# A change to a kernel

A Trainium2 kernel in raw Bass. Each change is traced through the code before it is run; then its result is given, and at the end why.

## The inputs

From the reference program:

~~~python
kernel_name = 'mk_adj_preln_d1_adj_r2_95023a'
_drawn_inputs = setup_inputs
def setup_inputs(seed: int=0):
    np.random.seed(seed)
    _w = jnp.asarray
    def _rec_inputs():
        import jax
        import jax.numpy as jnp
        _gk = jax.random.key(seed)
        x = -1.394e-06 + 0.9999 * jax.random.normal(jax.random.fold_in(_gk, 1), (4096, 256), jnp.float32)
        _a = jax.random.bernoulli(jax.random.fold_in(_gk, 2), 0.000976562, (4096, 4096))
        _a = jnp.logical_or(_a, jnp.swapaxes(_a, -1, -2))
        _a = jnp.logical_or(_a, jnp.eye(4096, dtype=bool))
        adj = _a
        return (x, adj)
    x, adj = _rec_inputs()
    def _L0_gnn_setup():
        import jax, jax.numpy as jnp
        import numpy as np
        import math
        N = 4096
        D_IN = 256
        LOCAL_D = 256
        GLOBAL_D = 256
        key = jax.random.key(seed)
        ks = jax.random.split(key, 16)
        s = 1.0 / math.sqrt(D_IN)
        adj = jax.random.bernoulli(ks[0], 0.01, (N, N))
        adj = adj | jnp.eye(N, dtype=bool)
        return {'adj_matrix': adj, 'x': jax.random.normal(ks[1], (N, D_IN), jnp.float32), 'masked_x': jax.random.normal(ks[2], (N, D_IN), jnp.float32), 'Wlq': jax.random.normal(ks[3], (D_IN, LOCAL_D), jnp.float32) * s, 'Wlk': jax.random.normal(ks[4], (D_IN, LOCAL_D), jnp.float32) * s, 'Wlv': jax.random.normal(ks[5], (D_IN, D_IN), jnp.float32) * s, 'blv': jax.random.normal(ks[6], (D_IN,), jnp.float32) * 0.01, 'Wgq': jax.random.normal(ks[7], (D_IN, GLOBAL_D), jnp.float32) * s, 'Wgk': jax.random.normal(ks[8], (D_IN, GLOBAL_D), jnp.float32) * s, 'Wgv': jax.random.normal(ks[9], (D_IN, D_IN), jnp.float32) * s, 'bgv': jax.random.normal(ks[10], (D_IN,), jnp.float32) * 0.01, 'Wes': jax.random.normal(ks[11], (D_IN, 1), jnp.float32) * s, 'Wev': jax.random.normal(ks[12], (D_IN, D_IN), jnp.float32) * s, 'bev': jax.random.normal(ks[13], (D_IN,), jnp.float32) * 0.01}
    _L0_gnn_all = _L0_gnn_setup()
    _L0_gnn_in = {k: v for k, v in _L0_gnn_all.items() if k in ('masked_x', 'Wlq', 'Wlk', 'Wlv', 'blv', 'Wgq', 'Wgk', 'Wgv', 'bgv', 'Wes', 'Wev', 'bev')}
    del _L0_gnn_all
    return {'x': x, 'adj': adj, 'L0_gnn_masked_x': _L0_gnn_in['masked_x'], 'L0_gnn_Wlq': _L0_gnn_in['Wlq'], 'L0_gnn_Wlk': _L0_gnn_in['Wlk'], 'L0_gnn_Wlv': _L0_gnn_in['Wlv'], 'L0_gnn_blv': _L0_gnn_in['blv'], 'L0_gnn_Wgq': _L0_gnn_in['Wgq'], 'L0_gnn_Wgk': _L0_gnn_in['Wgk'], 'L0_gnn_Wgv': _L0_gnn_in['Wgv'], 'L0_gnn_bgv': _L0_gnn_in['bgv'], 'L0_gnn_Wes': _L0_gnn_in['Wes'], 'L0_gnn_Wev': _L0_gnn_in['Wev'], 'L0_gnn_bev': _L0_gnn_in['bev']}
def setup_inputs(seed=0):
    import zlib
    import numpy as np
    out = dict(_drawn_inputs(seed))
    spreads = {}
    factors = {'L0_gnn_blv': 8.0,
     'L0_gnn_Wgq': 4.893,
     'L0_gnn_Wgk': 5.133,
     'L0_gnn_Wgv': 2.667,
     'L0_gnn_bgv': 8.0,
     'L0_gnn_bev': 64.0}
    for name, (base, spread) in spreads.items():
        noise = np.random.default_rng([zlib.crc32(name.encode()), seed]).standard_normal(out[name].shape)
        drawn = base * np.exp(spread * noise) if base else spread * noise
        out[name] = jnp.asarray(drawn.astype(out[name].dtype))
    for name, factor in factors.items():
        out[name] = (out[name] * factor).astype(out[name].dtype)
    return out
~~~

## The kernel

This version passes the check below. Parts that the changes do not touch are left out, as marked.

~~~python
from contextlib import ExitStack
import concourse.bass as bass
from concourse import mybir
P = 128
F32, F16, U8, I32 = mybir.dt.float32, mybir.dt.float16, mybir.dt.uint8, mybir.dt.int32
ALU, ACT = mybir.AluOpType, mybir.ActivationFunctionType
AX_X = mybir.AxisListType.X
BLOCK = 512
CPB = BLOCK // P
GROUP = 2 * BLOCK
CPG = GROUP // P
H_SCALE = 2.0 ** 10
Q_TOP = 2.0 ** 12
W_SCALE = 2.0 ** 14
V_SCALE = 2.0 ** 10
LN_P_SCALE = 10.397207708399179
EPS = 1e-5
MASKED = 1e9
TINY = 1e-18
def build(nc, x, adj, mxT, mx, WlqT, WlkT, Wlv, blv, WgqT, WgkT, Wgv, bgv, Wes, Wev, bev, out):
    N, D = x.shape
    T = N // P
    NB = N // BLOCK
    NG = N // GROUP
    DC = D // P
    NP = T // 2
    NPER = NP * NG
    PC = 12
    QH = 3
# ... lines 30 to 37 left out
    SCALE = float(D) ** -0.5
    x_groups = x.rearrange("(g j p) d -> g p j d", p=P, j=CPB)
# ... lines 40 to 44 left out
    with ExitStack() as ctx:
# ... lines 46 to 54 left out
        ps_u = psum("ps_u", [P, 2, 2 * D])
        ps_q = psum("ps_q", [P, 2, 2 * D])
        ps_mean = ps_u[:, 0, 0:DC]
        ps_gstep = ps_u[:, 0, 8:8 + DC]
        ps_side = ps_u[:, 0, 16:24].rearrange("p (n t a) -> p n t a", n=2, t=2)
        ps_gv = ps_u[:, 0, D:2 * D]
        ps_xrow = ps_gv
        ps_pro = ps_u[:, 1]
        ps_norm = ps_x[:, 0, D:D + 1]
        hT = sb("hT", [P, T, 2 * DC, P], F16)
        hW = sb("hW", [P, NG, 3, 2, BLOCK], F16)
        v_rows = sb("v_rows", [P, T, 2 * D], F16)
        h_rows = v_rows
        s32 = sb("s32", [P, NS, 2, GROUP])
        xg = s32[:, 3:5].rearrange("p s t k -> p (s t k)").rearrange("p (g j d) -> p g j d", g=XG, j=CPB)
        p_base = sb("p_base", [P, 2 * GROUP])
        p_hl = p_base[:, :].bitcast(F16).rearrange("p (u a k) -> p u a k", u=2, a=2)
        h32 = p_base[:, :].rearrange("p (g j d) -> p g j d", g=2, j=CPB)
# ... lines 73 to 86 left out
        mge = sb("mge", [P, DC, D + 2])
        m_sb = mge[:, :, 0:D]
# ... lines 89 to 92 left out
        mxT_q = sb("mxT_q", [P, 2, DC, P])
        mxT_f = sb("mxT_f", [P, 2, DC, P])
# ... lines 95 to 100 left out
        ident = xm[:, 1, 0, 0:P]
# ... lines 102 to 117 left out
        xbar_bc = m_base[:, D:2 * D].rearrange("p (c d) -> p c d", c=DC)
# ... lines 119 to 137 left out
        cq = sb("cq", [P, 2, 2])
        invc = sb("invc", [P, 4, 2])
        big = sb("big", [P, 2, 2, 2])
# ... lines 141 to 168 left out
        s_hT = [sem(f"s_hT{i}") for i in range(NB)]
# ... lines 170 to 185 left out
        s_mps, s_m = sem("s_mps"), sem("s_m")
# ... lines 187 to 189 left out
        s_xbar, s_xrow, s_gk, s_gstep, s_gev, s_side, s_sidec, s_ges = (
            sem(n) for n in ("s_xbar", "s_xrow", "s_gk", "s_gstep", "s_gev", "s_side", "s_sidec", "s_ges"))
        s_q, s_rowscale, s_cq, s_invc, s_big, s_gsc = (
            sem(n) for n in ("s_q", "s_rowscale", "s_cq", "s_invc", "s_big", "s_gsc"))
        s_qf, s_qs, s_qhi, s_qlo = (sem(n) for n in ("s_qf", "s_qs", "s_qhi", "s_qlo"))
        s_t1, s_t2, s_t4, s_t3, s_tw = (sem(n) for n in ("s_t1", "s_t2", "s_t4", "s_t3", "s_tw"))
        s_t3sum, s_t3hi, s_eye = (sem(n) for n in ("s_t3sum", "s_t3hi", "s_eye"))
# ... lines 197 to 211 left out
        def plain(g, c, b, hl):
            return hT[:, (2 * g + b) * CPB:(2 * g + b + 1) * CPB, hl * DC + c, :]
# ... lines 214 to 217 left out
            return 16 * (count // size + 1)
        def wino(p):
# ... lines 220 to 231 stand in the diff
        WARM_2 = 6
        def rows_done(g):
# ... lines 234 to 240 left out
        def turn_q_bank(t):
            return (ps_u[:, 1, 0:D], ps_x[:, 1, 0:D])[t]
        def turn_keys(g, i, hl):
            k = g * CPB + 2 * i
# ... lines 245 to 249 left out
        def v_bank(n):
            return (ps_u[:, 1], ps_q[:, 1], ps_q[:, 0])[n % 3]
# ... lines 252 to 271 left out
        def _(sp):
            def load_x(g):
                if g >= XG:
                    sp.wait_ge(s_h, CPB * (g - XG + 1))
                    sp.wait_ge(s_bn, CPB * (g - XG + 1))
# ... lines 277 to 280 left out
            def transpose_h(g):
# ... lines 282 to 290 left out
                sp.dma_start_transpose(
                    hT[:, g * CPB:(g + 1) * CPB].rearrange("p k c q -> p (k c) q"),
                    h_rows[:, g * CPB:(g + 1) * CPB].rearrange("p k d -> p (k d)")).then_inc(s_hT[g], 16)
# ... lines 294 to 322 left out
            def load_adj(p):
                if p >= 2:
                    sp.wait_ge(s_bias, 2 * (p - 1))
                n, g = p // NG, p % NG
                sp.dma_start(adj8[:, p % 2], adj_pairs[n][:, :, g * GROUP:(g + 1) * GROUP]).then_inc(s_adj[p % 2], 16)
            def load_mxT_q(n):
                if n == 1:
                    sp.dma_start(mxT_f[:, :, :, :], mxT_pairs[n]).then_inc(s_mxq1, 16)
                    return
                if n >= 2:
                    sp.wait_ge(s_q, n)
                    sp.wait_ge(s_side, 1)
                sp.dma_start(mxT_q[:, :, :, :], mxT_pairs[n]).then_inc(s_mxq, 16)
            def load_mxT_f(n):
                sp.wait_ge(s_side, 1)
                if n >= 1:
                    sp.wait_ge(s_e, n)
                sp.dma_start(mxT_f[:, :, :, :], mxT_pairs[n]).then_inc(s_mxf, 16)
# ... lines 341 to 375 left out
            load_mxT_q(0)
            load_mxT_q(1)
# ... lines 378 to 394 stand in the diff
                if g == 6:
                    sp.dma_start(wgv_sb, cols(Wgv)).then_inc(s_wgv, 16)
                    with nc.allow_non_contiguous_dma(reason="a column of 256 words"):
                        sp.dma_start(mge[:, :, D + 1:D + 2], cols(Wes)).then_inc(s_wgv, 16)
            transpose_q(1)
            load_adj(4)
            for dst, src in ((blv_b, blv), (bev_b, bev), (bgv_b, bgv)):
                sp.dma_start(dst[:, :], src.partition_broadcast(P)).then_inc(s_bc, 16)
            sp.dma_start(wev_sb[:, :, :], cols(Wev)).then_inc(s_wev, 16)
            load_mxT_q(2)
            for p in range(4, NPER + LAG_E + 1):
                if p + 1 < NPER:
                    load_adj(p + 1)
# ... lines 408 to 439 left out
        def _(pool):
            nc.gpsimd.memset(ones16[:, :], 1.0).then_inc(s_const, 1)
            nc.gpsimd.memset(ones32[:, :], 1.0).then_inc(s_const, 1)
            nc.gpsimd.memset(eps_sb[:, :], EPS / H_SCALE ** 2).then_inc(s_const, 1)
# ... lines 444 to 452 stand in the diff
                        k = g * CPB + 2 * i
                        nc.gpsimd.tensor_copy(h_rows[:, k:k + 2, 0:D], h32[:, g % 2, 2 * i:2 * i + 2]).then_inc(s_hhi, 1)
# ... lines 455 to 458 left out
                pool.wait_ge(s_h, CPB * (g + 1))
                nc.gpsimd.tensor_copy(h_rows[:, g * CPB:(g + 1) * CPB, 0:D], h32[:, g % 2]).then_inc(s_hhi, 1)
                pool.wait_ge(s_hhi, rows_done(g))
                nc.gpsimd.tensor_tensor(h_rows[:, g * CPB:(g + 1) * CPB, D:2 * D], h32[:, g % 2],
                                        h_rows[:, g * CPB:(g + 1) * CPB, 0:D], ALU.subtract).then_inc(s_hlo, 1)
# ... lines 464 to 470 left out
            def split(src, hi, lo, done):
                pool.wait_ge(s_tw, step[0])
                nc.gpsimd.tensor_copy(hi, src).then_inc(s_tw, 1)
                step[0] += 1
                pool.wait_ge(s_tw, step[0])
                nc.gpsimd.tensor_tensor(lo, src, hi, ALU.subtract).then_inc(done, 1)
# ... lines 477 to 533 left out
            def mask_bias_first(u):
                pool.wait_ge(s_bias, 1)
                nc.gpsimd.tensor_scalar(bias[:, u].rearrange("p b k -> p (b k)"), adj8[:, 0, u], big[:, 0, 0, u:u + 1],
# ... lines 537 to 543 stand in the diff
            keys_t2(0)
            keys_t4(0)
# ... lines 546 to 574 left out
        def _(act):
            def h_deviation(g, i=0):
                b = g % XG
                tiles = slice(2 * i, 2 * i + 2) if g == 0 else slice(0, CPB)
                act.wait_ge(s_mv, CPB * g + tiles.stop)
                if g == 0 and i == 0:
                    act.wait_ge(s_const, 3)
                if g >= XG:
                    act.wait_ge(s_rs, stat_step(g - XG, 1))
                nc.scalar.activation(sd[:, b, tiles], mv[:, b, tiles, 1], ACT.Sqrt, bias=eps_sb[:, 0:1],
                                     scale=1.0 / H_SCALE ** 2).then_inc(s_sd, 1)
            def h_apply(g, i=0):
                b = g % XG
                act.wait_ge(s_nb, stat_step(g, i))
                if g >= 2:
                    act.wait_ge(s_hlo, rows_done(g - 2))
                if 2 <= g < TP + 2:
                    act.wait_ge(s_tr, 2 * (g - 1))
                for j in range(2 * i, 2 * i + 2) if g in (0, 2) else range(CPB):
                    nc.scalar.activation(h32[:, g % 2, j], xg[:, b, j], ACT.Relu, bias=nb_h[:, b, j:j + 1],
                                         scale=rs_h[:, b, j:j + 1]).then_inc(s_h, 1)
# ... lines 596 to 599 left out
            def q_first(t):
                act.wait_ge(*((s_cq, 1) if t else (s_cq0, 1)))
                at = (A11, A21)[t]
                nc.scalar.activation(f32q[:, at:at + 2], ps_q[:, t, 0:D].rearrange("p (c d) -> p c d", c=DC), ACT.Copy,
                                     scale=cq[:, 0, t:t + 1]).then_inc(s_qf, 1)
            def q_turn_high(t):
                act.wait_ge(s_qtr, t + 1)
                at = (A11, A21)[t]
                nc.scalar.activation(qT[:, 0, at:at + 2], turn_q_bank(t).rearrange("p (c q) -> p c q", c=DC),
                                     ACT.Copy).then_inc(s_qthi, 1)
# ... lines 610 to 614 left out
            def v_high(n):
                act.wait_ge(s_vp, n + 1)
                nc.scalar.activation(v_rows[:, 2 * n:2 * n + 2, 0:D],
                                     v_bank(n).rearrange("p (k d) -> p k d", k=2), ACT.Copy,
                                     scale=V_SCALE / (H_SCALE * W_SCALE)).then_inc(s_vhi, 1)
            def q_scale(n):
                act.wait_ge(s_cq, n + 1)
                act.wait_ge(s_gsc, n + 1)
                if n >= 2:
                    act.wait_ge(s_qlo, n - 1)
                for t, at in ((1, A21), (0, A11)):
                    rows = f32q[:, 4 + at:6 + at] if n == 1 else ps_q[:, t, 0:D].rearrange("p (c d) -> p c d", c=DC)
                    scale = cqs[:, t:t + 1] if n >= QH else cq[:, n % 2, t:t + 1]
                    nc.scalar.activation(f32q[:, at:at + 2], rows, ACT.Copy, scale=scale).then_inc(s_qf, 1)
# ... lines 629 to 636 left out
            def mx_high(n):
# ... lines 638 to 642 left out
                nc.scalar.activation(mx_hl[:, :, 0], mx_rows, ACT.Copy).then_inc(s_mhi, 1)
            def q_high(n):
                if n >= 2:
                    act.wait_ge(s_qT[(n - 1) % 2], q_ready(n - 1))
                if NG * n >= PC:
                    act.wait_ge(s_qs, 4 * (n - PC // NG + 1))
                    nc.scalar.activation(q_hl[:, 0], f32q[:, 1:8], ACT.Copy).then_inc(s_qhi, 1)
                else:
                    act.wait_ge(s_qf, 2 * n + 3)
                    nc.scalar.activation(q4[:, 0], f32q[:, 0:4], ACT.Copy).then_inc(s_qhi, 1)
            q4 = q_hl[:, :, :, :].rearrange("p a f d -> p (a f d)")[:, 0:8 * P].rearrange("p (a f d) -> p a f d", a=2, d=P)
            def mask_bias(u):
                p, t = u // 2, u % 2
                n = p // NG
                if t == 0:
                    act.wait_ge(s_adj[p % 2], ring(p, 2))
                    act.wait_ge(s_big, 2 * n + 2)
                if u == 2:
                    act.wait_ge(s_bias, 2)
                if u >= NBI:
                    v = u - NBI
                    if v % 2 == 0:
                        act.wait_ge(s_o11, v // 2 + 1)
                        act.wait_ge(s_o12, v // 2 + 1)
                    else:
                        act.wait_ge(s_o21, v // 2 + 1)
                        act.wait_ge(s_o22, v // 2 + 1)
                nc.scalar.activation(bias[:, u % NBI].rearrange("p b k -> p (b k)"), adj8[:, p % 2, t], ACT.Identity,
                                     bias=big[:, n % 2, 1, t:t + 1], scale=big[:, n % 2, 0, t:t + 1]
                                     ).then_inc(s_bias, 1)
            def exp_unit(u):
                p, t = u // 2, u % 2
                n, g = p // NG, p % NG
                if u % (2 * NG) == 0:
                    act.wait_ge(s_negm, n + 1)
                    if n == 0:
                        act.wait_ge(s_hlo, rows_done(NB - 1))
                    else:
                        act.wait_ge(s_w, n - 1)
                nc.scalar.activation(s32[:, p % NS, t], s32[:, p % NS, t], ACT.Exp, bias=negm[:, n % 2, t:t + 1],
                                     scale=invc[:, n % 4, t:t + 1], accum_out=psums[:, n % 2, t, g:g + 1]
# ... lines 684 to 688 left out
            def p_high(u):
# ... lines 690 to 703 left out
                nc.scalar.activation(p_rows(u)[:, 0], s32[:, p % NS, t], ACT.Copy).then_inc(s_phi, 1)
            def keys_t3_high(g):
                act.wait_ge(s_t3sum, g + 1)
                nc.scalar.activation(plain(g, 0, 1, 0), ps_q[:, g % 2].rearrange("p (j q) -> p j q", q=P), ACT.Copy
                                     ).then_inc(s_t3hi, 1)
# ... lines 709 to 717 stand in the diff
            h_apply(0, 1)
            q_first(1)
            turn_high(0, 0)
            q_turn_high(0)
# ... lines 722 to 769 stand in the diff
                n = (p + 3) // NG
# ... lines 771 to 782 stand in the diff
                    p_high(u)
                    if u % (2 * NG) == 0:
                        side_exp((p - LAG_E) // NG)
                if p % NG == 2 and 2 <= n < NP:
                    q_high(n)
# ... lines 788 to 799 left out
                if p + 1 < NPER:
                    mask_bias(2 * p + 2)
                if p % NG == 1 and 2 <= n < NP:
                    q_scale(n)
        @block.tensor
        def _(pe):
            def split_product(n, weight, width):
                for t in range(2):
                    first = True
                    for x_half, w_half in ((1, 0), (0, 1), (0, 0)):
                        for c in range(DC):
                            last = nc.tensor.matmul(ps_q[:, t, 0:width], mx_home(n)[:, t, x_half, c], weight[:, w_half, c],
                                                    start=first, stop=x_half + w_half == 0 and c == DC - 1)
                            first = False
                return last
            def project(n, width):
# ... lines 816 to 827 left out
                if n == 2:
                    pe.wait_ge(s_vlo, T // 2 - 1)
                    pe.wait_ge(s_gev, 4)
# ... lines 831 to 835 left out
                    split_product(n, m_hl, width).then_inc(s_q, 1)
                    return
# ... lines 838 to 843 stand in the diff
                    if n == 0 and t == 0:
                        last.then_inc(s_qfirst, 1)
                last.then_inc(s_q, 1)
            def turn_half(g, i):
                pe.wait_ge(s_h, CPB * g + 2 * i + 2)
                bank = turn_bank(g, i)
                for j in range(2):
                    for c in range(DC):
                        last = nc.tensor.matmul(bank[:, (j * DC + c) * P:(j * DC + c + 1) * P],
                                                h32[:, g % 2, 2 * i + j, c * P:(c + 1) * P], ident, start=True, stop=True)
                last.then_inc(s_tr, 1)
            def turn_q(t):
                pe.wait_ge(s_qf, t + 1)
                at = (A11, A21)[t]
                for c in range(DC):
# ... lines 859 to 873 stand in the diff
                return qT[:, n % 2, hl * 4 + f]
            def product(bank, n, g, f, keys, start, stop):
# ... lines 876 to 975 left out
            def keys_t3_sum(g):
# ... lines 977 to 980 left out
                for k, (c, hl) in enumerate(((1, 0), (1, 1), (0, 0), (0, 1))):
                    last = nc.tensor.matmul(ps_q[:, g % 2, :], eye16[:, 1 - c], plain(g, c, 1, hl), start=k == 0,
                                            stop=k == 3)
                last.then_inc(s_t3sum, 1)
            def es_values(n):
# ... lines 986 to 1000 left out
                for t in range(2):
                    for c in range(DC):
                        last = nc.tensor.matmul(ps_q[:, t, 0:D], mxT_f[:, t, c], wev_sb[:, c], start=c == 0,
                                                stop=c == DC - 1)
                last.then_inc(s_e, 1)
            def es_values_end():
                pe.wait_ge(s_o12, NPER)
                for t in range(2):
                    first = True
                    for x_half, w_half in ((1, 0), (0, 1), (0, 0)):
                        for c in range(DC):
                            last = nc.tensor.matmul(ps_v[:, t * D:(t + 1) * D], mx_home(NP - 1)[:, t, x_half, c],
# ... lines 1013 to 1015 left out
                last.then_inc(s_e, 1)
            def v_product(n):
                if n == 0:
                    pe.wait_ge(s_wlo, 1)
                if n >= 3:
                    pe.wait_ge(s_vlo, n - 2)
                k = n // 2
                pe.wait_ge(*keys_ready(k))
                bank = v_bank(n)
                for j in range(2):
                    first = True
                    for h_half, w_half in ((1, 0), (0, 1), (0, 0)):
                        for c in range(DC):
                            last = nc.tensor.matmul(bank[:, j * D:(j + 1) * D], hT[:, 2 * n + j, h_half * DC + c],
                                                    w_hl[:, w_half, c], start=first,
                                                    stop=h_half + w_half == 0 and c == DC - 1)
                            first = False
                last.then_inc(s_vp, 1)
            def mean_columns(g):
                pe.wait_ge(s_hhi, rows_done(g))
                pe.wait_ge(s_hlo, rows_done(g))
                if g == 0:
                    pe.wait_ge(s_qf, 3)
                for kc in range(g * CPB, (g + 1) * CPB):
                    for c in range(DC):
                        for hl in range(2):
                            at = hl * D + c * P
                            last = nc.tensor.matmul(ps_mean[:, c:c + 1], h_rows[:, kc, at:at + P], ones16[:, 0:1],
                                                    start=kc + c + hl == 0, stop=kc == T - 1 and hl == 1,
                                                    skip_group_check=True)
                if g == NB - 1:
                    last.then_inc(s_xbar, 1)
            def weight_product(left, right):
                for ic in range(DC):
# ... lines 1050 to 1056 stand in the diff
            pe.wait_ge(s_const, 2)
# ... lines 1058 to 1064 stand in the diff
            turn_q(0)
            turn_half(0, 1)
            turn_q(1)
            project(1, D)
# ... lines 1069 to 1074 stand in the diff
                    turn_half(1, 0)
                    turn_half(1, 1)
                    pe.wait_ge(s_wtop, 1)
                    nc.tensor.matmul(ps_norm, ones32[:, :], w_top[:, :], start=True, stop=True).then_inc(s_wsum, 1)
                    mean_columns(0)
# ... lines 1080 to 1096 stand in the diff
            for ic in range(DC):
                for c in range(DC):
# ... lines 1099 to 1105 stand in the diff
            for p in range(4, NPER + LAG_V + 1):
                es = p % NG == 3 and 0 <= (p - 11) // NG < NP - 2
                if p < PC:
                    for t in range(2):
                        for b in range(2):
                            if p == PC - 2 and t:
# ... lines 1112 to 1119 stand in the diff
                    old = p - 1
                    if p < NPER:
# ... lines 1122 to 1153 left out
                if p == 6:
                    pe.wait_ge(s_nrm, 2)
                    pe.wait_ge(s_vlo, T // 2)
                    nc.tensor.matmul(ps_u[:, 1, 0:2], ones32[:, :], nrm[:, :], start=True, stop=True).then_inc(s_nsum, 1)
                n = p // NG + 1
                if p % NG == 0 and 2 <= n < NP:
                    project(n, D + 2)
        @block.vector
# ... lines 1162 to 1168 stand in the diff
                    dve.wait_ge(s_x[b], 16 * (g // XG + 1))
                for j in tiles:
                    nc.vector.bn_stats(st6[:, b, j], xg[:, b, j]).then_inc(s_bn, 1)
                for j in tiles:
                    dve.wait_ge(s_bn, CPB * g + j + 1)
                    nc.vector.bn_aggr(mv[:, b, j], st6[:, b, j]).then_inc(s_mv, 1)
            def h_scales(g, i=0):
                b = g % XG
                tiles = slice(2 * i, 2 * i + 2) if g == 0 else slice(0, CPB)
                dve.wait_ge(s_sd, stat_step(g, i))
                if g >= XG:
                    dve.wait_ge(s_h, CPB * (g - XG + 1))
                nc.vector.reciprocal(rs_h[:, b, tiles], sd[:, b, tiles]).then_inc(s_rs, 1)
                dve.wait_ge(s_rs, stat_step(g, i))
                dve.wait_ge(s_mv, CPB * g + tiles.stop)
                nc.vector.scalar_tensor_tensor(nb_h[:, b, tiles], mv[:, b, tiles, 0], -1.0, rs_h[:, b, tiles], ALU.mult,
                                               ALU.mult).then_inc(s_nb, 1)
# ... lines 1186 to 1189 left out
            def q_first(t):
# ... lines 1191 to 1194 left out
                nc.vector.tensor_scalar(rclamp[:, t:t + 1], rmax[:, t:t + 1], TINY, 2.0 / Q_TOP, ALU.max, ALU.mult
# ... lines 1196 to 1208 left out
            def q_rows(n):
                k = scale_steps(n)
                dve.wait_ge(s_q, n + 1)
                rows = ps_q[:, :, 0:D]
                if n == 1:
                    dve.wait_ge(s_qf, 3)
                    rows = f32q[:, 4:8].rearrange("p (t c) d -> p t (c d)", t=2)
                nc.vector.tensor_reduce(rmax[:, ::-1] if n == 1 else rmax[:, :], rows, AX_X, ALU.max,
                                        apply_absolute_value=True).then_inc(s_rowscale, 1)
                if n >= QH:
                    dve.wait_ge(s_mu, n - QH + 1)
                    nc.vector.tensor_tensor(gs_es[:, n % 4], ps_q[:, :, D:D + 2],
                                            mu[:, n % 4, :, 0:1].broadcast_to([P, 2, 2]), ALU.mult).then_inc(s_gsc, 1)
                elif n == 2:
                    nc.vector.tensor_copy(gs_es[:, n % 4], ps_q[:, :, D:D + 2]).then_inc(s_gsc, 1)
                else:
                    dve.sem_inc(s_gsc, 1)
                dve.wait_ge(s_rowscale, k + 1)
                if n >= QH:
                    nc.vector.tensor_tensor(rtrue[:, :], rmax[:, :], mu[:, n % 4, :, 0], ALU.mult).then_inc(s_rowscale, 1)
                    k += 1
                    dve.wait_ge(s_rowscale, k + 1)
                rows_top = rtrue if n >= QH else rmax
                nc.vector.tensor_scalar(rclamp[:, :], rows_top[:, :], TINY, 2.0 / Q_TOP, ALU.max, ALU.mult
                                        ).then_inc(s_rowscale, 1)
                dve.wait_ge(s_rowscale, k + 2)
                nc.vector.tensor_scalar(cq[:, n % 2].bitcast(I32), rclamp[:, :].bitcast(I32), 0x7F800000, 0x7F800000,
                                        ALU.bitwise_and, ALU.bitwise_xor).then_inc(s_rowscale if n >= QH else s_cq, 1)
                if n >= QH:
                    dve.wait_ge(s_rowscale, k + 3)
                    nc.vector.tensor_tensor(cqs[:, :], cq[:, n % 2], mu[:, n % 4, :, 0], ALU.mult).then_inc(s_cq, 1)
                nc.vector.tensor_scalar(rpow[:, :].bitcast(I32), rclamp[:, :].bitcast(I32), 0x7F800000, None,
                                        ALU.bitwise_and).then_inc(s_rowscale, 1)
            def q_row_scales(n):
                dve.wait_ge(s_rowscale, scale_steps(n + 1))
                nc.vector.tensor_scalar(invc[:, n % 4], rpow[:, :], 0.5 / H_SCALE, None, ALU.mult).then_inc(s_invc, 1)
# ... lines 1245 to 1251 stand in the diff
                    side_top(n)
            def weight_tops():
                dve.wait_ge(s_gev, 4)
                dve.wait_ge(s_wgv, 32)
                nc.vector.tensor_reduce(nrm[:, 0:1], mge[:, :, :].rearrange("p c d -> p (c d)"), AX_X, ALU.max,
# ... lines 1257 to 1260 left out
            def weight_scales():
                dve.wait_ge(s_nsum, 1)
                nc.vector.tensor_scalar(ncl[:, :], ps_u[:, 1, 0:2], TINY, 2.0 ** -13, ALU.max, ALU.mult).then_inc(s_ncl, 1)
# ... lines 1264 to 1269 left out
                nc.vector.tensor_scalar(unw[:, :], npow[:, :], 0.25, None, ALU.mult).then_inc(s_unw, 1)
            def weights_low():
                dve.wait_ge(s_mwhi, 1)
                nc.vector.scalar_tensor_tensor(m_hl[:, 1], mge[:, :, :], nscale[:, 0:1], m_hl[:, 0], ALU.mult, ALU.subtract
                                               ).then_inc(s_mwlo, 1)
            def wev_low():
                dve.wait_ge(s_wvhi, 1)
                nc.vector.scalar_tensor_tensor(wev_hl[:, 1], wev_sb[:, :, :], nscale[:, 1:2], wev_hl[:, 0], ALU.mult,
                                               ALU.subtract).then_inc(s_wvlo, 1)
            def mx_scale(n):
# ... lines 1280 to 1283 left out
                nc.vector.tensor_scalar(mcl[:, :], mmax[:, :], TINY, 2.0 ** -13, ALU.max, ALU.mult).then_inc(s_mcl, 1)
# ... lines 1285 to 1394 left out
            def local_rows(n):
# ... lines 1396 to 1401 left out
                for t in range(2):
                    dve.wait_ge(s_c2, 2 * n + t + 1)
                    nc.vector.scalar_tensor_tensor(t_rows(n)[:, t], ps_u[:, n % 2, t * D:(t + 1) * D], r_u[:, t:t + 1],
                                                   r12[:, t], ALU.mult, ALU.add).then_inc(s_c1, 1)
# ... lines 1406 to 1409 left out
            def es_rows(n):
# ... lines 1411 to 1413 left out
                for t in range(2):
                    dve.wait_ge(s_r, 4 * n + 2 * t + 2)
                    scale = wes[:, t:t + 1] if n >= QH else w3[:, t, 1:2]
# ... lines 1417 to 1426 left out
            def v_low(n):
                dve.wait_ge(s_vhi, n + 1)
                nc.vector.scalar_tensor_tensor(
                    v_rows[:, 2 * n:2 * n + 2, D:2 * D], v_bank(n).rearrange("p (k d) -> p k d", k=2),
                    V_SCALE / (H_SCALE * W_SCALE), v_rows[:, 2 * n:2 * n + 2, 0:D], ALU.mult, ALU.subtract
                    ).then_inc(s_vlo, 1)
# ... lines 1433 to 1436 left out
            def w_scales():
                dve.wait_ge(s_wsum, 1)
                nc.vector.tensor_scalar(w_cl[:, :], ps_norm, TINY, 2.0 ** -13, ALU.max, ALU.mult).then_inc(s_wcl, 1)
# ... lines 1440 to 1444 left out
            def w_low():
                dve.wait_ge(s_whi, 1)
                nc.vector.scalar_tensor_tensor(w_hl[:, 1], wlv_sb, w_scale[:, 0:1], w_hl[:, 0], ALU.mult, ALU.subtract
                                               ).then_inc(s_wlo, 1)
                dve.wait_ge(s_wcl, 2)
                nc.vector.tensor_scalar(v_unit[:, :], w_pow[:, :], W_SCALE / 2 / V_SCALE, None, ALU.mult
                                        ).then_inc(s_vunit, 1)
            def out_pair(k):
                if k % 2 == 0:
                    out11(k // 2)
                    out21(k // 2)
                else:
                    out12(k // 2)
                    out22(k // 2)
            h_stats(0, 0)
            h_scales(0, 0)
            h_stats(0, 1)
            q_first(0)
            h_scales(0, 1)
            q_first(1)
            h_stats(1)
# ... lines 1466 to 1468 left out
            h_scales(1)
            q_turn_low(1)
            h_stats(2)
# ... lines 1472 to 1524 stand in the diff
                    dve.wait_ge(s_gstep, 2)
                    for k in range(2):
                        nc.vector.tensor_copy(gs_es[:, k], ps_side[:, k]).then_inc(s_sidec, 1)
                    dve.wait_ge(s_bc, 48)
                    nc.vector.tensor_tensor(gv_b[:, :], ps_gv, bgv_b[:, :], ALU.add).then_inc(s_gev, 1)
# ... lines 1530 to 1532 left out
                if p == 7:
                    dve.wait_ge(s_gev, 5)
                    nc.vector.tensor_tensor(gv_b[:, :], gv_b[:, :], blv_b[:, :], ALU.subtract).then_inc(s_gev, 1)
                    nc.vector.tensor_tensor(bev_b[:, :], bev_b[:, :], blv_b[:, :], ALU.subtract).then_inc(s_gev, 1)
# ... lines 1537 to 1542 left out
                if p < PC:
                    if p == 4:
                        row_max(0)
                    if low and u:
# ... lines 1547 to 1559 stand in the diff
                        q_rows(m)
# ... lines 1561 to 1569 stand in the diff
                        keys_t3_low(1)
                    if project:
                        q_row_scales(m)
# ... lines 1573 to 1660 left out
def kernel(x, adj, L0_gnn_masked_x, L0_gnn_Wlq, L0_gnn_Wlk, L0_gnn_Wlv, L0_gnn_blv, L0_gnn_Wgq, L0_gnn_Wgk,
# ... lines 1662 to 1666 left out
    N, D = mx.shape
# ... lines 1668 to 1691 left out
~~~

## The check

Each version is built for the chip and then run in the instruction-level simulator with its race detector on. The run must end, and the outputs must be finite and agree with the reference within bounds. A version can fail by a data race, a semaphore race, a deadlock, NaN or inf, wrong values, a read of memory that it has not written, or a refusal by the build. The simulator fills memory that was never written with NaN and refuses most reads of bytes that still belong to an earlier tile.

## Change 1, to the kernel above

~~~diff
--- before.py
+++ after.py
@@ -220,12 +220,8 @@
             return PC <= p < NPER
         def low_on_dve(u):
             return u // 2 + LAG_E < PC - 2
-        V_AT = {2: (0, 1, 2), 3: (3, 4), 4: (5,), 5: (6, 7), 6: (8,), 7: (9, 10), 8: (11, 12), 9: (13, 14, 15)}
-        V_OUT_AT = {4: (0, 1, 2), 5: (3, 4), 6: (5, 6, 7), 7: (8,)}
-        BIAS_AT = {4: (2, 3), 5: (4,), 6: (5,), 7: (6,)}
-        OUT_AT = {5: (2,), 6: (3,), 7: (4,)}
-        X_AT = {1: (4, 5), 2: (6,), 4: (7,)}
-        Q1_AT = 7
+        V_AT = {2: (0, 1, 2), 3: (3, 4), 4: (5, 6), 5: (7, 8), 6: (9, 10), 7: (11, 12)}
+        X_AT = {1: (4, 5), 2: (6, 7)}
         HALVES = 3
         TP = 2
         WARM = 8
@@ -378,17 +374,17 @@
             load_x(1)
             sp.dma_start(wlv_sb, cols(Wlv)).then_inc(s_wlv, 16)
             load_x(2)
+            load_adj(0)
             load_x(3)
-            load_adj(0)
             for g in range(NB):
                 if g >= TP:
                     transpose_h(g)
                 if g == 1:
                     load_adj(1)
-                if g in (4, 5):
-                    load_adj(g - 2)
                 for k in X_AT.get(g, ()):
                     load_x(k)
+                if g in (3, 4):
+                    load_adj(g - 1)
                 if g == 5:
                     for dst, src in ((wgq_t, WgqT), (wgk_t, WgkT)):
                         sp.dma_start(dst, cols(src)).then_inc(s_wg, 16)
@@ -444,9 +440,15 @@
             pool.wait_ge(s_const, 2)
             nc.gpsimd.affine_select(ident, ones32[:, :], pattern=[[-1, P]], compare_op=ALU.is_equal, fill=0.0, base=0,
                                     channel_multiplier=1).then_inc(s_const, 1)
+            def big_first():
+                for i, sign in enumerate((1.0, -1.0)):
+                    nc.gpsimd.tensor_scalar(big[:, 0, i], cq[:, 0], sign * MASKED * H_SCALE, None, ALU.mult
+                                            ).then_inc(s_big, 1)
             def h_low(g):
                 if g < HALVES:
                     for i in range(2):
+                        if g == 0 and i == 1:
+                            big_first()
                         pool.wait_ge(s_h, CPB * g + 2 * i + 2)
                         if g == 0:
                             pool.wait_ge(s_cq, 1)
@@ -537,7 +539,7 @@
                                         big[:, 0, 1, u:u + 1], ALU.mult, ALU.add).then_inc(s_bias, 1)
             for g in range(NB):
                 h_low(g)
-                if g == 2:
+                if g == 0:
                     mask_bias_first(1)
             q_low(1)
             keys_t1(0)
@@ -709,9 +711,9 @@
             act.dma_start(wk_t, WlkT.rearrange("(c p) d -> p c d", p=P)).then_inc(s_wqk, 16)
             act.dma_start(xg[:, 0, 2:4], x_groups[0][:, 2:4]).then_inc(s_x[0], 16)
             h_deviation(0, 0)
-            act.wait_ge(s_mps, 1)
-            nc.scalar.activation(m_sb, ps_pro.rearrange("p (c d) -> p c d", c=DC), ACT.Copy,
-                                 scale=SCALE).then_inc(s_m, 1)
+            for c in range(DC):
+                act.wait_ge(s_mps, c + 1)
+                nc.scalar.activation(m_sb[:, c], ps_pro[:, c * D:(c + 1) * D], ACT.Copy, scale=SCALE).then_inc(s_m, 1)
             h_apply(0, 0)
             h_deviation(0, 1)
             q_first(0)
@@ -722,48 +724,53 @@
             h_deviation(1)
             turn_high(0, 1)
             q_turn_high(1)
+            mask_bias(0)
             h_apply(1)
             h_deviation(2)
             q_keep()
             turn_high(1, 0)
             turn_high(1, 1)
             h_apply(2, 0)
-            h_apply(2, 1)
             act.wait_ge(s_wscale, 1)
             nc.scalar.activation(w_hl[:, 0], wlv_sb, ACT.Copy, scale=w_scale[:, 0:1]).then_inc(s_whi, 1)
+            h_apply(2, 1)
             h_deviation(3)
-            mask_bias(0)
             h_apply(3)
             h_deviation(4)
-            for g in range(4, NB):
-                h_apply(g)
-                if g == 4:
-                    for n in V_OUT_AT[g]:
-                        v_high(n)
-                if 4 < g < NB - 1:
-                    h_deviation(g + 1)
-                if g == 5:
-                    for n in V_OUT_AT[g]:
-                        v_high(n)
-                for u in BIAS_AT.get(g, ()):
-                    mask_bias(u)
-                if g == 4:
-                    h_deviation(g + 1)
-                if g == Q1_AT:
-                    q_scale(1)
-                    q_high(1)
-                if g >= 6:
-                    for n in V_OUT_AT[g]:
-                        v_high(n)
+            v_high(0)
+            h_apply(4)
+            v_high(1)
+            v_high(2)
+            h_deviation(5)
+            mask_bias(2)
+            h_apply(5)
+            mask_bias(3)
+            v_high(3)
+            v_high(4)
+            h_deviation(6)
+            h_apply(6)
+            mask_bias(4)
+            v_high(5)
+            h_deviation(7)
+            h_apply(7)
+            v_high(6)
+            mask_bias(5)
+            q_scale(1)
+            q_high(1)
             act.wait_ge(s_const, 4)
             for k in range(2):
                 nc.scalar.activation(eye16[:, k], ident, ACT.Copy, scale=1.0 - 2.0 * k).then_inc(s_eye, 1)
+            v_high(7)
+            v_high(8)
+            mask_bias(6)
+            v_high(9)
+            v_high(10)
             mask_bias(7)
-            for n in V_AT[NB - 1]:
-                v_high(n)
-            for n in V_AT[NB]:
-                v_high(n)
+            v_high(11)
+            v_high(12)
             mask_bias(8)
+            v_high(13)
+            v_high(14)
             for p in range(4, NPER + LAG_E):
                 if p < NPER:
                     mask_bias(2 * p + 1)
@@ -771,12 +778,9 @@
                 u = 2 * (p - LAG_E)
                 live = 0 <= u < 2 * NPER
                 if p == 4:
-                    for k in V_AT[9][0:2]:
-                        v_high(k)
+                    v_high(T // 2 - 1)
                     exp_unit(0)
                     p_high(0)
-                    for k in V_AT[9][2:6]:
-                        v_high(k)
                     side_exp(0)
                 if live and u:
                     exp_unit(u)
@@ -838,6 +842,8 @@
                 src = mxT_f if n == 1 else mxT_q
                 for t in range(2):
                     for c in range(DC):
+                        if n == 0 and t == 0:
+                            pe.wait_ge(s_m, c + 1)
                         bank = ps_u[:, 0, t * D:(t + 1) * D] if n == 1 else ps_q[:, t, 0:width]
                         last = nc.tensor.matmul(bank, src[:, t, c], mge[:, c, 0:width], start=c == 0,
                                                 stop=c == DC - 1)
@@ -859,15 +865,16 @@
                     last = nc.tensor.matmul(turn_q_bank(t)[:, c * P:(c + 1) * P], f32q[:, at + c], ident, start=True,
                                             stop=True)
                 last.then_inc(s_qtr, 1)
-            def side_scores():
+            def side_scores(n):
                 pe.wait_ge(s_gev, 4)
                 pe.wait_ge(s_wgv, 32)
-                for n, src in ((0, mxT_q), (1, mxT_f)):
-                    for t in range(2):
-                        for c in range(DC):
-                            last = nc.tensor.matmul(ps_side[:, n, t], src[:, t, c], mge[:, c, D:D + 2], start=c == 0,
-                                                    stop=c == DC - 1)
-                last.then_inc(s_side, 1)
+                src = (mxT_q, mxT_f)[n]
+                for t in range(2):
+                    for c in range(DC):
+                        last = nc.tensor.matmul(ps_side[:, n, t], src[:, t, c], mge[:, c, D:D + 2], start=c == 0,
+                                                stop=c == DC - 1)
+                if n:
+                    last.then_inc(s_side, 1)
             def q_form(n, f, hl):
                 if NG * n >= PC:
                     return qT[:, n % 2, hl * 7 + f - 1]
@@ -1050,7 +1057,7 @@
                     for c in range(DC):
                         last = nc.tensor.matmul(ps_pro[:, ic * D:(ic + 1) * D], left[:, c, ic * P:(ic + 1) * P],
                                                 right[:, c], start=c == 0, stop=c == DC - 1)
-                last.then_inc(s_mps, 1)
+                    last.then_inc(s_mps, 1)
             def keep_busy(count):
                 for _ in range(count):
                     nc.tensor.matmul(ps_w[:, 0:P], ones32[:, :], ones32[:, :], start=True, stop=True)
@@ -1058,7 +1065,6 @@
             keep_busy(WARM)
             pe.wait_ge(s_wqk, 32)
             weight_product(wq_t, wk_t)
-            pe.wait_ge(s_m, 1)
             project(0, D)
             pe.wait_ge(s_const, 4)
             turn_half(0, 0)
@@ -1069,6 +1075,8 @@
             for b in range(1, NB):
                 if b > TP:
                     mean_columns(b - 1)
+                if b == NB - 1:
+                    mean_columns(b)
                 for t in range(2):
                     classic((b - 1) // 2, t, (b - 1) % 2)
                 if b == 1:
@@ -1080,17 +1088,13 @@
                 if b == TP:
                     mean_columns(b - 1)
                 if b == NB - 1:
-                    v_product(V_AT[b][0])
-                    mean_columns(b)
-                for n in V_AT.get(b, ())[b == NB - 1:]:
+                    pe.wait_ge(s_eye, 2)
+                    pe.wait_ge(s_gev, 3)
+                    for c in range(DC):
+                        last = nc.tensor.matmul(ps_xrow[:, c * P:(c + 1) * P], xbar_bc[:, c], ident, start=True, stop=True)
+                    last.then_inc(s_xrow, 1)
+                for n in V_AT.get(b, ()):
                     v_product(n)
-            pe.wait_ge(s_eye, 2)
-            pe.wait_ge(s_gev, 3)
-            for c in range(DC):
-                last = nc.tensor.matmul(ps_xrow[:, c * P:(c + 1) * P], xbar_bc[:, c], ident, start=True, stop=True)
-            last.then_inc(s_xrow, 1)
-            for n in V_AT[NB]:
-                v_product(n)
             for t in range(2):
                 classic(3, t, 1)
             pe.wait_ge(s_gk, DC)
@@ -1099,7 +1103,10 @@
                     last = nc.tensor.matmul(ps_gstep[:, ic:ic + 1], wgq_t[:, c, ic * P:(ic + 1) * P],
                                             gk[:, c:c + 1], start=c == 0, stop=c == DC - 1)
             last.then_inc(s_gstep, 1)
-            side_scores()
+            v_product(13)
+            side_scores(0)
+            v_product(14)
+            side_scores(1)
             for c in range(DC):
                 last = nc.tensor.matmul(ps_gv, xbar_bc[:, c], wgv_sb[:, c], start=c == 0, stop=c == DC - 1)
             last.then_inc(s_gstep, 1)
@@ -1112,8 +1119,8 @@
                                 keys_t3_sum(b)
                             classic(p, t, b)
                             p_times_v(p, 8 * t + 4 * b, 8 * t + 4 * b + 4)
-                            for k in V_AT.get(NB + p - 3, ())[4 * t + 2 * b:4 * t + 2 * b + 2]:
-                                v_product(k)
+                            if p == 4 and t + b == 0:
+                                v_product(T // 2 - 1)
                     if es:
                         es_values((p - 11) // NG)
                 else:
@@ -1162,7 +1169,7 @@
         def _(dve):
             def h_stats(g, i=0):
                 b = g % XG
-                tiles = range(2 * i, 2 * i + 2) if g == 0 else range(CPB)
+                tiles = range(2 * i, 2 * i + 2) if g in (0, 3) else range(CPB)
                 if g == 0 and i == 0:
                     dve.wait_ge(s_x0_half, 16)
                 else:
@@ -1245,7 +1252,7 @@
                 dve.wait_ge(s_cq, n + 1)
                 if n >= 2:
                     dve.wait_ge(s_bias, 2 * NG * (n - 1))
-                for i, sign in enumerate((1.0, -1.0)):
+                for i, sign in enumerate((1.0, -1.0)[:2 * min(n, 1)]):
                     nc.vector.tensor_scalar(big[:, n % 2, i], cq[:, n % 2], sign * MASKED * H_SCALE, None, ALU.mult
                                             ).then_inc(s_big, 1)
                 if n >= 2:
@@ -1472,53 +1479,59 @@
             w_tops()
             h_scales(2)
             q_row_scales(0)
+            h_stats(3, 0)
             turn_low(1, 0)
             w_scales()
             turn_low(1, 1)
-            h_stats(3)
+            h_stats(3, 1)
             w_low()
             h_scales(3)
             h_stats(4)
             out11(0)
             h_scales(4)
             out21(0)
+            v_low(0)
+            h_stats(5)
             out_pair(1)
-            for g in range(4, NB):
-                if 4 < g < NB - 1:
-                    h_scales(g + 1)
-                for k in OUT_AT.get(g, ()):
-                    out_pair(k)
-                if g == Q1_AT:
-                    q_rows(1)
-                    q_row_scales(1)
-                for n in V_OUT_AT[g]:
-                    v_low(n)
-                if g == 4:
-                    h_stats(5)
-                    h_scales(5)
-                if g + 2 < NB:
-                    h_stats(g + 2)
+            h_scales(5)
+            v_low(1)
+            v_low(2)
+            h_stats(6)
+            out_pair(2)
+            h_scales(6)
+            v_low(3)
+            v_low(4)
+            h_stats(7)
+            out_pair(3)
+            h_scales(7)
+            v_low(5)
+            q_rows(1)
+            q_row_scales(1)
+            v_low(6)
+            out_pair(4)
+            v_low(7)
+            v_low(8)
             out_pair(5)
+            v_low(9)
+            v_low(10)
             dve.wait_ge(s_xbar, 1)
             nc.vector.tensor_scalar(xbarT[:, :], ps_mean, 1.0 / (N * H_SCALE), None, ALU.mult).then_inc(s_gev, 1)
             dve.wait_ge(s_gev, 1)
             for c in range(DC):
                 nc.vector.tensor_scalar(xbar_bc[:, c], ones32[:, :], xbarT[:, c:c + 1], None, ALU.mult).then_inc(s_gev, 1)
-            for n in V_AT[NB - 1][0:1]:
-                v_low(n)
             out_pair(6)
-            for n in V_AT[NB - 1][1:]:
-                v_low(n)
+            v_low(11)
             dve.wait_ge(s_wg, 32)
             dve.wait_ge(s_xrow, 1)
             for c in range(DC):
                 nc.vector.tensor_tensor_reduce(out=gk_junk[:, c], in0=ps_xrow, in1=wgk_t[:, c], scale=SCALE, scalar=0.0,
                                                op0=ALU.mult, op1=ALU.add, accum_out=gk[:, c:c + 1]).then_inc(s_gk, 1)
+            v_low(12)
             dve.wait_ge(s_gstep, 1)
             nc.vector.tensor_copy(mge[:, :, D:D + 1], ps_gstep.rearrange("p (c a) -> p c a", a=1)).then_inc(s_gev, 1)
             out_pair(7)
-            for n in V_AT[NB]:
-                v_low(n)
+            v_low(13)
+            v_low(14)
             for p in range(4, NPER + LAG_E):
                 n = p // NG - 1
                 if p == 4:
@@ -1547,13 +1560,10 @@
                         p_low(u)
                     out11(p)
                     if p == 4:
-                        for k in V_AT[9][0:2]:
-                            v_low(k)
+                        v_low(T // 2 - 1)
                     out12(p)
                     if p == 4:
                         p_low(0)
-                        for k in V_AT[9][2:4]:
-                            v_low(k)
                     if step == 3:
                         mx_scale((p + 5) // NG)
                     if project:
@@ -1561,9 +1571,6 @@
                     if low:
                         p_low(u + 1)
                     out21(p)
-                    if p == 4:
-                        for k in V_AT[9][4:6]:
-                            v_low(k)
                     out22(p)
                     if p == PC - 2:
                         keys_t3_low(0)
~~~

### Trace

1. The hunks, in order.
 - Tables: `V_AT` becomes {2:(0,1,2), 3:(3,4), 4:(5,6), 5:(7,8), 6:(9,10), 7:(11,12)}. `X_AT` becomes {1:(4,5), 2:(6,7)}. The OUT/BIAS/Q1 tables go.
 - SP: `load_adj(0)` goes before `load_x(3)`; `load_adj(2)` and `load_adj(3)` move to g=3 and 4 (`s_adj`, `s_bias`).
 - Pool: new `big_first` writes `big[:, 0]` (`s_big`). `mask_bias_first(1)` moves to g=0.
 - ACT: the `m_sb` copy is split per c (`s_mps`, `s_m`, `ps_pro`). `mask_bias`, `v_high`, `q_scale(1)`, `q_high(1)` and `eye16` are reordered.
 - PE: `project(0)` waits `s_m` per c. `side_scores(n)` is split. `weight_product` increments `s_mps` per ic. `mean_columns(7)`, the xrow product and v_products 11 to 15 move.
 - DVE: `h_stats(3)` is split, `big` for n=0 is dropped, and `v_low`/`out_pair` are reordered.

2. Sizes. D=256, N=4096, T=32, NB=8, NG=4, NP=16, DC=2. `ps_u` is `[P, 2, 2 * D]` in fp32, so each `ps_u[:, k]` is 512 words, 2048 bytes, which is one bank. `ps_pro = ps_u[:, 1]`, so both of its halves share that bank.

3. SP loads. `load_x(7)` at g=2 waits `s_h` >= 16 and `s_bn` >= 16. Could this block a transpose that `h_apply(3)` needs? ACT reaches `h_apply(3)` through groups 0 to 2 and `rows_done(1)`, with groups 0 and 1 turned on PE. No transpose of group 3 is needed. `load_adj(3)` at g=4 waits `s_bias` >= 4, met by `mask_bias(3)` after `h_apply(5)`. That needs `h_scales(5)`, which follows `out_pair(1)`, the PE work of b=2. No transpose of group 5 is involved, so there is no cycle.

4. `big_first`. It reads `cq[:, 0]` at i=1 of g=0, after the i=0 pass ran `pool.wait_ge(s_cq, 1)`. The DVE `q_first` internals are partly left out, but ACT's t=1 wait on `s_cq` places that increment after the t=1 column. DVE is a strict FIFO. The DVE slice `(1.0, -1.0)[:2 * min(n, 1)]` is empty for n=0 and full for n>=1, so `s_big` is still 2, then 4. Could DVE's n=1 increments meet ACT's wait for 2? `q_row_scales(1)` follows `v_low(5)`, which needs `v_high(5)`, which ACT issues after `mask_bias(0)`. That closes it. Operands are SBUF fp32 on Pool, so they are legal.

5. `mask_bias_first(1)` now stands before `h_low(1)` and waits `s_bias` >= 1 from `mask_bias(0)`. Before that, ACT needs its earlier group 0 work, group 0 turns, q turns and `h_deviation(1)`, and `mask_bias(0)` itself waits `s_adj` and `s_big`; none waits for `h_low(1)`. Pool reading Pool-written `big` is ordered by ACT's wait `s_big` >= 2 followed by `s_bias`. `adj8[:, 0]` is ordered by the same chain.

6. V rows alias h rows. `v_high(n)` overwrites group n//2, which `mean_columns(n//2)` must have read. Trips: b=2 has n=2, group 1, after `mean_columns(1)`; b=4 has n=6, group 3, after `mean_columns(3)`; b=7 has n=12, group 6, after means 6 and 7. Products 13 to 15 come later. `v_product` also waits `keys_ready(k)`. This closes.

7. V banks and counts. n=3 waits `s_vlo` >= 1, n=4 waits 2, n=10 waits 8, n=13 waits 11, n=14 waits 12, n=15 waits 13. DVE issues `v_low(11)` after `out_pair(6)`, and v_product 11 follows xrow. xrow needs `s_eye` 2 and `s_gev` 3. ACT issues `eye16` after `q_high(1)`, which needs DVE's `q_rows(1)`, placed before `v_low(6)`. `s_gev` 3 follows `v_low(10)` and `out_pair(5)`, both satisfiable from b<=6 work. `out_pair(6)` needs masks 6 and 7, which ACT issues after v_high 8 and 10, also b<=6. No cycle is seen in the printed lines; `NBI` and the waits of `classic` are left out.

8. Bank `ps_u[:, 0]` late on. xrow follows `s_gev` >= 3, hence the DVE read of `ps_mean`. gstep follows `s_gk` 2, hence the xrow reads. `side_scores(0)` waits `s_gev` 4, hence the gstep read. Products 13 and 14 lie in `ps_q[:, 1]` and `ps_q[:, 0]`. DVE reads `ps_side` only after `s_gstep` 2. The xg alias in `s32[:, 3]` is safe, since `out_pair(6)` follows `mean_columns(7)` and so all of `h_apply`.

9. `h_stats(3, 0)` and `(3, 1)` cover tiles 0,1 and 2,3. The `s_bn` and `s_mv` totals stay 16, and `h_scales(3)` follows both. Clean.

10. The split of `m_sb`. PE: `last.then_inc(s_mps, 1)` now sits inside the ic loop. At ic=0 it writes `ps_pro[:, 0:256]` with two matmuls, then increments `s_mps` to 1. With no wait it goes on to ic=1, two fp32 matmuls into `ps_pro[:, 256:512]`. ACT: `act.wait_ge(s_mps, c + 1)` passes at 1 for c=0 and reads `ps_pro[:, 0:256]`. Bytes: the read is 0 to 1023 and the write 1024 to 2047, which are disjoint. The values are therefore right, and `first_mm` clears only bits.

11. Is the bank shared, and does anything keep the two apart? By step 2 it is one bank, over all 128 partitions. The Trainium skill's PSUM page says a TensorE write and a ScalarE read in one bank and quadrant at once raise a collision even at disjoint columns, and that the guard must be by bank. The old code waited for the single increment after ic=1. Now the only edge is from ic=0 to the read; PE's wait `pe.wait_ge(s_m, c + 1)` in `project(0)` stands after the ic=1 matmuls. Nothing separates them.

12. Do they meet in time? ic=1 issues straight behind ic=0 on PE, and ACT has finished `h_deviation(0, 0)` or is waiting at that point. If `h_deviation` is late, because x arrives after the weights, the read might fall after ic=1. The order is unconstrained either way. Elsewhere the kernel guards banks as such: ACT's `q_scale` waits `s_gsc` although it never reads `gs_es`; that wait, like the `s_cq` wait before it, orders its `ps_q` read after DVE's read of columns D:D+2. The q turns likewise use half of two different banks.

13. The remaining part of that split: `project(0)` waits `s_m` 1 then 2 at t=0, and t=1 follows both. `m_sb[:, c]` holds the rows of ic=c. Values agree.

14. Weighing. The orders, aliases and counts of the reshuffle close on the printed lines. The one open fault is the unordered ScalarE read against the TensorE write in the bank of `ps_pro`, met near the very start. The forecast is a PSUM bank conflict there; the doubt is whether the two accesses are judged by order or only by overlap.

Verdict before the run: it fails with a data race (chance of passing: 30 in 100).

### Result

The version failed with a data race.

~~~text
PsumBankConflict: PSUM bank conflict (core 0): Activation READ(ps_u) and the earlier PE WRITE(ps_u) both use PSUM bank 5, partitions 0-31, and nothing orders them: the earlier instruction is PE instruction #12 and engine Activation is only synchronized with PE instructions through #10.
Prior Instruction I-3371 :  PE Matmult out=[dt.float32@ps_u_set+768:[[1024, 128], [1, 256]]] in=[dt.float32@pT_base_set+768:[[3072, 128], [1, 256]], dt.float32@pT_base_set+384:[[3072, 128], [1, 128]]] start_tensor_calc=False stop_tensor_calc=True tile_size=(128, 128) tile_position=(0, 0)  update:S[s_mps]++1
Current Instruction I-1810 : ACT Activation wait:S[s_mps]>=1 out=[dt.float32@mge_set:[[516, 128], [1, 256]]] in=[dt.float32@ps_u_set+512:[[1024, 128], [1, 256]], 0, 0.0625, 0] func=ActivationFunctionType.Copy  update:S[s_m]++1
~~~

## Trying a fix

Steps 10 and 11 found this: PE #12, writing `ps_u_set+768`, is ic=1's last matmul; Activation, reading `ps_u_set+512` after `s_mps` 1, is synchronized only through #10, the end of ic=0. The halves need separate banks: `ps_q[:, 1]` is free until `project(0)` has waited for `s_m` 2.

~~~diff
--- before.py
+++ after.py
@@ -61,4 +61,5 @@
         ps_xrow = ps_gv
         ps_pro = ps_u[:, 1]
+        ps_pro_half = (ps_pro[:, 0:D], ps_q[:, 1, 0:D])
         ps_norm = ps_x[:, 0, D:D + 1]
         hT = sb("hT", [P, T, 2 * DC, P], F16)
@@ -714,5 +715,5 @@
             for c in range(DC):
                 act.wait_ge(s_mps, c + 1)
-                nc.scalar.activation(m_sb[:, c], ps_pro[:, c * D:(c + 1) * D], ACT.Copy, scale=SCALE).then_inc(s_m, 1)
+                nc.scalar.activation(m_sb[:, c], ps_pro_half[c], ACT.Copy, scale=SCALE).then_inc(s_m, 1)
             h_apply(0, 0)
             h_deviation(0, 1)
@@ -1056,5 +1057,5 @@
                 for ic in range(DC):
                     for c in range(DC):
-                        last = nc.tensor.matmul(ps_pro[:, ic * D:(ic + 1) * D], left[:, c, ic * P:(ic + 1) * P],
+                        last = nc.tensor.matmul(ps_pro_half[ic], left[:, c, ic * P:(ic + 1) * P],
                                                 right[:, c], start=c == 0, stop=c == DC - 1)
                     last.then_inc(s_mps, 1)
~~~

ACT's first read stays in `ps_u[:, 1]` while ic=1 writes `ps_q[:, 1]`. ACT's second read follows `s_mps` 2, and `project(0)` writes only `ps_q[:, 0]` until its wait for `s_m` 2. No count or allocation changes. The remaining risks are a left-out use of `ps_q` near the start, and a later fault in the reshuffle that this early stop hid. The printed orders close, so passing is likelier than not. Chance of passing: 77 in 100.

The patched version passed the check.

The patch cures the fault: the two products now write different banks, and the early copy may still run beside the second product. It adds no wait and gives up no part of the change; `ps_q[:, 1]` is only borrowed until `s_m` reaches 2. That `ps_q[:, 1]` is free so early rests partly on left-out lines, which the passing run bears out, though the patched version was not run on a chip.

## Why change 1 failed

The deciding rule is in the message and in the Trainium skill's PSUM page: two engines are kept apart per bank and quadrant, disjoint columns included. Before the change, one increment followed both products, and ACT waited for it before its single copy of all of `ps_pro`. By that page, accesses that overlap in time on a chip raise `PSUM_COLLISION`, and readers mostly get wrong data; the overlap itself was not run.

The trace in hindsight. The forecast was right. Step 11 decided it, on the bank found in step 2 and the early increment found in step 10. One clause of step 10 is false: "The values are therefore right". Disjoint bytes do not ensure that, since a collision is raised on disjoint columns too, and a colliding reader mostly gets wrong data. The result settles step 14's doubt: the checker judges by order, as "nothing orders them" says. The clean closings of steps 3 to 9 agree with the patched version, which keeps those edits and passes; step 7 rested partly on left-out lines (`NBI`, the waits of `classic`).

To carry over. When one semaphore increment after several matmuls is split so that a reader starts after the first, check whether a later matmul writes a PSUM bank and quadrant that the read also uses, with nothing ordering the two; disjoint columns do not separate two engines.
